# A change to a kernel

A Trainium2 kernel in raw Bass. Each change is traced through the code before it is run; then its result is given, and at the end why.

## The inputs

From the reference program:

~~~python
kernel_name = 'mk_xattn_ffn_d1_seqx_r4_6fd75a'
~~~

The reference program's inputs, by name, type and shape:

~~~text
x: float32 [1, 2048, 256]
ctx_1024: float32 [1, 1601, 256]
mask_BxS2_bk0: bool [1, 1601]
L0_xattn_ln_x_g: float32 [256]
L0_xattn_ln_x_b: float32 [256]
L0_xattn_ln_l_g: float32 [256]
L0_xattn_ln_l_b: float32 [256]
L0_xattn_q_gamma: float32 [64]
L0_xattn_k_gamma: float32 [64]
L0_xattn_W_q: float32 [256, 256]
L0_xattn_W_kv: float32 [256, 512]
L0_xattn_W_out: float32 [256, 256]
L0_xattn_b_out: float32 [256]
L0_ffn_w1: float32 [1024, 256]
L0_ffn_conv_w: float32 [1024, 1, 3]
L0_ffn_conv_b: float32 [1024]
L0_ffn_w2: float32 [256, 1024]
~~~

## The kernel

This version passes the check below. Parts that the changes do not touch are left out, as marked.

~~~python
from contextlib import ExitStack
import numpy as np
import concourse.bass as bass
from concourse import mybir
ALU = mybir.AluOpType
ACT = mybir.ActivationFunctionType
AX = mybir.AxisListType
F32 = mybir.dt.float32
F16 = mybir.dt.float16
BF16 = mybir.dt.bfloat16
I32 = mybir.dt.int32
# ... lines 12 to 17 stand in the diff
MASKED = -60000.0
SAFE = 78.0
SHIFT = -4.0
SHRINK = 1.0 - 0.75 / 256.0
class Chain:
    def __init__(self, engine, sem, before=0, passed=None):
        self.engine, self.sem, self.before, self.n, self.passed = engine, sem, before, 0, passed
    def __call__(self, instruction):
        self.n += 1
        instruction.then_inc(self.sem, 1)
        self.engine.wait_ge(self.sem, self.before + self.n)
        if self.passed is not None:
            self.engine.sem_inc(self.passed, 1)
# ... lines 31 to 35 left out
):
    S, D = x.shape[1], x.shape[2]
# ... lines 38 to 40 left out
    H = INNER // DH
    HID = w1.shape[0]
    T = S // P
    KD = D // P
    J = HID // P
# ... lines 46 to 49 left out
    NT = 2 * (XP + CP)
    QUAD = 4
# ... lines 52 to 54 left out
    NCH = S // CHUNK
    SUB = CHUNK // P
    VW = 2 * DH + 1
# ... lines 58 to 65 stand in the diff
    crow = ctx_in.rearrange("a s d -> (a s) d")
    es = ExitStack()
    with es:
        def sb(name, shape, dt):
            return es.enter_context(nc.sbuf_tensor(name, shape, dt))
        def sem(name):
            return es.enter_context(nc.semaphore(name))
        sc = [es.enter_context(nc.psum_tensor(f"sc{i}", [P, 2, 512], F32)) for i in range(2)]
        heads = es.enter_context(nc.psum_tensor("heads", [P, 2, 512], F32))
        bx = es.enter_context(nc.psum_tensor("bx", [P, 512], F32))
        by = es.enter_context(nc.psum_tensor("by", [P, 512], F32))
        bank = [sc[0][:, 0, :], sc[0][:, 1, :], sc[1][:, 0, :], sc[1][:, 1, :], heads[:, 0, :], heads[:, 1, :], bx[:, :], by[:, :]]
        xs = sb("xs", [P, NT, D], F32)
# ... lines 79 to 90 left out
        w1t = sb("w1t", [P, KD, HID], F16)
        w2t = sb("w2t", [P, J, D], F16)
        ident = sb("ident", [P, P], F32)
        ident16 = sb("ident16", [P, P], F16)
        ones = sb("ones", [P, P], F32)
# ... lines 96 to 99 left out
        cw = sb("cw", [P, J, 3], F32)
        cb = sb("cb", [P, J], F32)
# ... lines 102 to 106 left out
        wmean = sb("wmean", [P, 4], F32)
        st = sb("st", [P, 2, 6], F32)
        mv = sb("mv", [P, 2, 2], F32)
        rs = sb("rs", [P, 4, 2], F32)
        ss = sb("ss", [P, 3, 2 * 2 * H], F32)
        rec = sb("rec", [P, 2, SUB], F32)
        fst = sb("fst", [P, 2, 6], F32)
# ... lines 114 to 120 stand in the diff
            at[0] += words
            assert at[0] <= arena.shape[1]
            return arena[:, at[0] - words:at[0]]
        wqkv = view(KD * 3 * INNER).rearrange("p (k n) -> p k n", k=KD)
        z = view(2 * D).rearrange("p (t d) -> p t d", t=2)
# ... lines 126 to 134 left out
        xd = view(KD * 2 * (S + 2) // 2).bitcast(F16).rearrange("p (k e c) -> p k e c", k=KD, e=2)
# ... lines 136 to 140 left out
        kqs = prob[:, 0, 0, :].bitcast(F16).rearrange("p (e c) -> p e c", e=2)
        mqs = prob[:, 0, 1, :]
        mrow = strip[:, :]
        shrow = strip[:, :].bitcast(F16).rearrange("p (h c) -> p h c", h=H)
        w1raw = xs[:, T + J:T + 2 * J, :].rearrange("p j d -> p (j d)")
# ... lines 146 to 160 stand in the diff
            count_ready scale_ready limit_ready max_ps max_step max_taken qst_ready kq_ready shift_col shift_ps
            shift_ready mrow_ready mcol_ps kb_ready stats_step rstd_step rstd_ready z_ready zt_ready
            lnt_ready proj_ready raw_ready vhi_ready vlo_ready sq_ready ss_ready rms_ready qkn_ready
# ... lines 164 to 172 stand in the diff
        scores_ready = [sem(f"scores_ready{j}") for j in range(QUAD)]
        exp_done = [sem(f"exp_done{j}") for j in range(QUAD)]
# ... lines 175 to 177 left out
        stored = [sem(f"stored{i}") for i in range(2)]
        block = es.enter_context(nc.Block())
        pq = bank[0].rearrange("p (t g c) -> p t g c", t=2, g=HP)
        zt = bank[1].rearrange("p (k t c) -> p k t c", k=KD, t=2)
# ... lines 182 to 195 stand in the diff
        def quads_of(engine):
            engine.wait_ge(s["count_ready"], 1)
            return engine.value_load(counti[64:65, 0:1], min_val=1, max_val=CP // 2) + XP // 2
        def unsafe(engine):
            engine.wait_ge(s["limit_ready"], 1)
            return engine.value_load(counti[64:65, 1:2], min_val=0, max_val=1)
        def projections(engine, turn):
# ... lines 203 to 214 left out
            with engine.If(nq > XP // 2 + 1):
                with engine.Fori(XP // 2, nq - 1) as n:
                    turn(n * 2, 0, C, C, C, C)
                    turn(n * 2 + 1, 1, C, C, C, C)
# ... lines 219 to 234 stand in the diff
            sp.dma_start(wqkv[:, :, 0:INNER], w_q.rearrange("(k p) n -> p k n", p=P)).then_inc(s["w_proj"], 16)
            sp.dma_start(wqkv[:, :, INNER:3 * INNER], w_kv.rearrange("(k p) n -> p k n", p=P)).then_inc(s["w_proj"], 16)
            for n in range(1, XP):
                sp.dma_start(xs[:, 2 * n:2 * n + 2, :], xt[:, 2 * n:2 * n + 2, :]).then_inc(d_x[n], 16)
# ... lines 239 to 246 left out
            sp.dma_start(xs[0:CREST, T + 2 * CFULL, :], crow[0:CREST, :]).then_inc(d_c[CFULL], 16)
            sp.dma_start(wout[:, :, :], w_out.rearrange("(k p) n -> p k n", p=P)).then_inc(s["w_rest"], 16)
            with nc.allow_non_contiguous_dma(reason="a few hundred numbers, one per partition"):
                sp.dma_start(cw[:, :, :], conv_w.rearrange("(j p) a t -> p j (a t)", p=P)).then_inc(s["w_rest"], 16)
                sp.dma_start(cb[:, :], conv_b.rearrange("(j p) -> p j", p=P)).then_inc(s["w_rest"], 16)
                sp.dma_start(bout[:, :], b_out.rearrange("(a d) -> a d", a=1).to_broadcast([P, D])).then_inc(s["w_rest"], 16)
            for d in d_x + d_c:
                sp.wait_ge(d, 16)
                sp.sem_inc(s["pairs_in"], 1)
            nq = quads_of(sp)
            def stage_keys(g, n, i, first=False):
                for pr in range(2):
                    if not first:
                        wait(sp, scores_ready[2 * pr + 1], n)
                        sp.sem_inc(s["passed"], 1)
                    sp.dma_start(kst[:, pr, :, :, :], kk[:, g, bass.ds(i * QUAD + 2 * pr, 2), :, :]).then_inc(k_staged[pr], 16)
# ... lines 263 to 272 left out
            sp.sem_inc(s["passed"], 1)
            sp.wait_ge(s["z_ready"], nq * 2 + 1)
            sp.sem_inc(s["passed"], 1)
            sp.dma_start(w1raw.rearrange("p (j d) -> p j d", j=J), w1.rearrange("(j p) d -> p j d", p=P)).then_inc(s["w_ffn"], 16)
            sp.dma_start(w2raw.rearrange("p (k n) -> p k n", k=KD), w2.rearrange("(k p) n -> p k n", p=P)).then_inc(s["w_ffn"], 16)
# ... lines 278 to 284 left out
            with sp.Fori(1, nq) as i:
                stage_keys(0, nq * ((NCH - 1) * HP) + i, i)
# ... lines 287 to 303 stand in the diff
            g.memset(ident[:], 0.0).then_inc(s["ident_ready"], 1)
            pool.wait_ge(s["ident_ready"], 1)
            g.affine_select(out=ident[:], in_=ident[:], compare_op=ALU.not_equal, fill=1.0, base=0,
                            pattern=[[-1, P]], channel_multiplier=1).then_inc(s["ident_ready"], 1)
            pool.wait_ge(s["ident_ready"], 2)
            g.tensor_copy(ident16[:], ident[:]).then_inc(s["ident_ready"], 1)
# ... lines 310 to 316 stand in the diff
                pool.sem_inc(s["passed"], 1)
                step = Chain(pool, s["rstd_step"], n * 6, s["passed"])
                step(g.tensor_scalar(rs[:, 0, :], mv[:, :, 1], LN_EPS, None, ALU.add))
                dst = 3 if kind == "context" else 1
                step(g.tensor_tensor(rs[:, dst, :], rs[:, 0, :], halves[:, 0:2], ALU.pow))
                if kind == "latent":
# ... lines 323 to 326 left out
                    g.tensor_tensor(rs[:, 3, :], rs[:, 2, :], rs[:, 1, :], ALU.mult).then_inc(s["rstd_ready"], 1)
                else:
                    pool.sem_inc(s["rstd_step"], 4)
                    pool.sem_inc(s["rstd_ready"], 1)
# ... lines 331 to 335 left out
            def turn(i, par, a, b, c, d):
                if a:
                    norm_scale(i + 3, a)
                if c:
                    heads_scale(i + 1, 0 if c == "latent" else H)
            nq = projections(pool, turn)
            def copy_heads(b):
                wait(pool, "ot_ps", b)
                g.tensor_copy(ost, att[:, bass.ds(b * 2, 2), :]).then_inc(s["ost_ready"], 1)
            def prep_scale(b):
                pool.wait_ge(s["prep_step"], 4 * b + 4)
                pool.sem_inc(s["passed"], 1)
                step = Chain(pool, s["rstd2_step"], b, s["passed"])
                step(g.tensor_scalar(frs[:, 0, :], fmv[:, :, 1], LN_EPS, None, ALU.add))
                g.tensor_tensor(frs[:, 1, :], frs[:, 0, :], halves[:, 0:2], ALU.pow).then_inc(s["rstd2_ready"], 1)
            def add_bias(b):
                xb = xs[:, bass.ds(b * 2, 2), :]
                g.tensor_tensor(xb, xb, bout[:, :].rearrange("p (a d) -> p a d", a=1).to_broadcast([P, 2, D]), ALU.add).then_inc(s["xb_ready"], 1)
# ... lines 354 to 357 left out
            with pool.Fori(0, NCH - 1) as c:
                for hp in range(HP):
                    b = c * HP + hp
                    if hp == 0:
                        pool.wait_ge(s["heads_done"], c * HP + HP)
# ... lines 363 to 394 stand in the diff
            e.memset(xs[:, T + 2 * CFULL:NT, :], 0.0)
            e.memset(mu8[64:65, :], 0).then_inc(s["zero_ready"], 1)
# ... lines 397 to 402 left out
            def count_context():
                dve.wait_ge(s["mask_in"], 16 * (CFULL + 1))
                step = Chain(dve, s["count_step"], 1)
# ... lines 406 to 410 left out
                e.tensor_scalar(mrow[64:65, T * P:NT * P], mu8[64:65, :], -MASKED, MASKED + SHIFT,
                                ALU.mult, ALU.add).then_inc(s["mrow_ready"], 1)
            def key_bias():
                dve.wait_ge(s["mcol_ps"], 1)
                e.tensor_copy(kb[:, T:NT], bx[:, 0:NT - T]).then_inc(s["kb_ready"], 1)
            def gamma_product():
                dve.wait_ge(s["w_norm"], 16 * 10)
                step = Chain(dve, s["scale_ready"], 0)
# ... lines 419 to 434 left out
                dve.sem_inc(s["passed"], 1)
# ... lines 436 to 439 left out
                    dve.sem_inc(s["passed"], 1)
# ... lines 441 to 448 left out
            def squares(n, g0):
                wait(dve, "sq_ready", n + 1)
                step = Chain(dve, s["ss_ready"], 2 * n)
# ... lines 452 to 478 left out
            def turn(i, par, a, b, c, d):
# ... lines 480 to 513 left out
                                dve.sem_inc(s["passed"], 1)
# ... lines 515 to 529 left out
            def weights_summed(n):
                dve.wait_ge(s["w_ffn"], 32)
                half = (w1raw, w2raw)[n // 2][:, n % 2 * (HID * D // P // 2):(n % 2 + 1) * (HID * D // P // 2)]
# ... lines 533 to 544 left out
            def weights_mean():
                dve.wait_ge(s["wsum_ps"], 1)
                step = Chain(dve, s["wmean_step"], 0)
                step(e.tensor_reduce(wmean[:, 2:4], bx[:, 0:4].rearrange("p (w n) -> p w n", w=2), AX.X, ALU.add))
                step(e.tensor_scalar(wmean[:, 0:2], wmean[:, 2:4], 1.0 / (HID * D), QUANT_EPS, ALU.mult, ALU.max))
                e.reciprocal(wmean[:, 2:4], wmean[:, 0:2]).then_inc(s["wmean_ready"], 2)
                dve.wait_ge(s["w_rest"], 64)
                e.tensor_scalar(cw[:, :, :], cw[:, :, :], wmean[:, 0:1], None, ALU.mult)
            def remainder(n, j):
                dve.wait_ge(exp_done[j], n + 1)
                e.scalar_tensor_tensor(out=rest[:, j, :, :], in0=prob[:, j, :, :], scalar=SHRINK, in1=probh[:, j, :, :],
                                       op0=ALU.mult, op1=ALU.subtract).then_inc(rest_ready[j], 1)
# ... lines 557 to 560 left out
            def sums_inverted(v):
                dve.wait_ge(s["out_ready"], v + 1)
                e.reciprocal(rec[:, :, :], wide[:, :, :, DH]).then_inc(s["rec_step"], 1)
            def heads_weighed(v, c, hp):
                dst = att[:, bass.ds(c * SUB, SUB), hp * 2 * DH:(hp + 1) * 2 * DH].rearrange("p s (e d) -> p e s d", e=2)
                dve.wait_ge(s["rec_step"], v + 1)
                dve.sem_inc(s["passed"], 1)
# ... lines 568 to 571 left out
            def first_quad(n, v, c, hp):
                remainder(n, 0)
                sums_inverted(v)
# ... lines 575 to 585 stand in the diff
                return xs[:, bass.ds(b * 2 + t, 1), :].rearrange("p a d -> p (a d)")
            def add_attention(b):
                dve.wait_ge(s["y_ps"], b + 1)
                e.tensor_tensor(pair_of_tiles(b), rows_bank(b)[1].rearrange("p (t d) -> p t d", t=2), pair_of_tiles(b), ALU.add).then_inc(s["x1_ready"], 1)
            def row_stats(b):
                dve.wait_ge(s["x1_ready"], b + 1)
                dve.sem_inc(s["passed"], 1)
                for t in range(2):
                    e.bn_stats(fst[:, t, :], tile_of(b, t)).then_inc(s["prep_step"], 1)
            def row_moments(b):
                dve.wait_ge(s["prep_step"], 4 * b + 2)
                dve.sem_inc(s["passed"], 1)
                for t in range(2):
                    e.bn_aggr(fmv[:, t, :], fst[:, t, :]).then_inc(s["prep_step"], 1)
            def row_normed(b):
                dve.wait_ge(s["rstd2_ready"], b + 1)
                dve.sem_inc(s["passed"], 1)
                for t in range(2):
                    last = e.tensor_scalar(y[:, t, :], tile_of(b, t), fmv[:, t, 0:1], frs[:, 1, t:t + 1], ALU.subtract, ALU.mult)
                last.then_inc(s["row_step"], 1)
            def row_largest(b):
                dve.wait_ge(s["row_step"], 7 * b + 1)
                e.tensor_reduce(fq[:, 0, :], y, AX.X, ALU.max, apply_absolute_value=True).then_inc(s["row_step"], 1)
            def row_scale(b):
                dve.wait_ge(s["row_step"], 7 * b + 2)
                e.tensor_scalar(fq[:, 1, :], fq[:, 0, :], QUANT_EPS, 1.0 / 127.0, ALU.max, ALU.mult).then_inc(s["row_step"], 1)
            def row_inverse(b):
                dve.wait_ge(s["row_step"], 7 * b + 3)
                e.reciprocal(fq[:, 2, :], fq[:, 1, :]).then_inc(s["row_step"], 1)
            def row_rounded(b):
                dve.wait_ge(s["row_step"], 7 * b + 4)
                dve.sem_inc(s["passed"], 1)
                for t in range(2):
                    last = e.tensor_scalar(y[:, t, :], y[:, t, :], fq[:, 2, t:t + 1], ROUND, ALU.mult, ALU.add)
                last.then_inc(s["row_step"], 1)
            def row_scaled_back(b):
                dve.wait_ge(s["row_step"], 7 * b + 5)
                dve.sem_inc(s["passed"], 1)
                for t in range(2):
                    last = e.tensor_scalar(y[:, t, :], y[:, t, :], ROUND, fq[:, 1, t:t + 1], ALU.subtract, ALU.mult)
                last.then_inc(s["row_step"], 1)
            def row_high(b):
                dve.wait_ge(s["row_step"], 7 * b + 6)
                wait(dve, "xd_ps", b)
                e.tensor_copy(dq16[:, 0, :, :], y).then_inc(s["row_step"], 1)
            def row_low(b):
                dve.wait_ge(s["row_step"], 7 * b + 7)
                e.tensor_tensor(dq16[:, 1, :, :], y, dq16[:, 0, :, :], ALU.subtract).then_inc(s["dq_ready"], 1)
# ... lines 634 to 657 left out
            with dve.Fori(0, NCH - 1) as c:
                for hp in range(HP):
# ... lines 660 to 679 left out
                    row_high(b)
                    row_low(b)
                    for j in range(1, QUAD):
                        remainder(first + nq - 1, j)
# ... lines 684 to 772 stand in the diff
            with nc.allow_non_contiguous_dma(reason="a few hundred numbers, one per partition"):
                for i, (gain, bias) in enumerate(((ln_l_g, ln_l_b), (ln_x_g, ln_x_b))):
                    act.dma_start(lng[:, i, :, 0], gain.rearrange("(k p) -> p k", p=P)).then_inc(s["w_norm"], 16)
                    act.dma_start(lng[:, i, :, 1], bias.rearrange("(k p) -> p k", p=P)).then_inc(s["w_norm"], 16)
# ... lines 777 to 781 left out
            act.wait_ge(s["consts"], 1)
# ... lines 783 to 789 left out
            def gains(n, kind):
                wait(act, "zt_ready", n + 1)
                wait(act, "proj_ready", n)
                for k in range(KD):
                    last = a_.activation(lnt[:, k, :, :], zt[:, k, :, :], ACT.Identity,
                                         scale=lng[:, kind, k, 0:1], bias=lng[:, kind, k, 1:2])
# ... lines 796 to 809 left out
            def turn(i, par, a, b, c, d):
                if d:
                    k_high(i)
                if d == "latent":
                    q_high(i)
                if b:
                    g0 = 0 if b == "latent" else H
                    wait(act, "qkn_ready", i + 1)
                    evacuate(i + 2, g0, par)
                    square(i + 2, g0, par)
                    v_high(i + 2)
                if a:
                    gains(i + 3, 0 if a == "latent" else 1)
                if isinstance(i, int) and i == -1:
                    act.wait_ge(s["scale_ready"], 2)
# ... lines 825 to 832 left out
                act.sem_inc(s["passed"], 1)
# ... lines 834 to 837 left out
            def heads_t(b):
                act.wait_ge(s["ot_ps"], b + 1)
                a_.activation(ot.rearrange("p t k c -> p (t k c)"), rows_bank(b)[0], ACT.Copy).then_inc(s["ot_ready"], 1)
            def rows_t(b):
                act.wait_ge(s["xd_ps"], b + 1)
                for t in range(2):
                    last = a_.activation(xd[:, :, :, bass.ds(b * 2 * P + t * P + 1, P)],
                                         rows_bank(b)[0].bitcast(F16).rearrange("p (t k e c) -> p t k e c", t=2, k=KD, e=2)[:, t, :, :, :], ACT.Copy)
                last.then_inc(s["xd_ready"], 1)
# ... lines 847 to 857 left out
            with act.Fori(0, NCH - 1) as c:
                for hp in range(HP):
# ... lines 860 to 862 left out
                    for j in range(QUAD):
                        exponential(first + 1, 1, j)
                        if j == 1:
                            heads_t(b)
# ... lines 867 to 915 stand in the diff
                wait(pe, "lnt_ready", n)
                for k in range(KD):
                    for t in range(2):
                        last = t_.transpose(zt[:, k, t, :], z[:, t, k * P:(k + 1) * P], ident[:, :])
# ... lines 920 to 950 left out
            def turn(i, par, a, b, c, d):
                if d:
                    transpose_qk(i, d)
                if b:
                    project(i + 2, b)
                if a:
                    transpose_z(i + 3)
                if isinstance(i, int) and i == XP - 3:
                    mask_columns()
# ... lines 960 to 964 left out
            def transpose_weights(w):
# ... lines 966 to 969 left out
                for j in range(J):
                    for k in range(KD):
                        if w == 0:
                            half, col, src = k, j, j * D + k * P
                        else:
                            half, col, src = j // 4, (j % 4) * KD + k, k * HID + j * P
# ... lines 976 to 982 left out
                pe.sem_inc(s["passed"], 1)
                pe.wait_ge(s["vlo_ready"], nq * 2)
                pe.sem_inc(s["passed"], 1)
# ... lines 986 to 991 left out
                        pe.sem_inc(s["passed"], 1)
# ... lines 993 to 997 left out
                                pe.sem_inc(s["passed"], 1)
# ... lines 999 to 1007 left out
                    pe.sem_inc(s["passed"], 1)
                if j % 2 == 0:
                    pe.wait_ge(k_staged[j // 2], n * 16 + 16)
                    pe.sem_inc(s["passed"], 1)
                wait(pe, exp_done[(j + 2) % QUAD], n + j // 2)
                pe.sem_inc(s["passed"], 1)
# ... lines 1014 to 1023 left out
            def values(hp, n, i, j, first, last_tile):
                pe.wait_ge(rest_ready[j], n + 1)
                for eh in range(2):
                    row = vt[:, bass.ds(i * (QUAD * H) + j * H + hp * 2 + eh, 1), :].rearrange("p a n -> p (a n)")
# ... lines 1028 to 1050 left out
            def transpose_heads(b):
                pe.wait_ge(s["ost_ready"], b + 1)
                if not isinstance(b, int) or b < NB - 2:
                    wait(pe, "xd_ready", b)
                for t in range(2):
                    for k in range(KD):
                        last = t_.transpose(rows_bank(b)[0][:, (t * KD + k) * P:(t * KD + k + 1) * P], ost[:, t, k * P:(k + 1) * P], ident[:, :])
                last.then_inc(s["ot_ps"], 1)
            def out_project(b):
                pe.wait_ge(s["ot_ready"], b + 1)
                wait(pe, "x1_ready", b)
                for t in range(2):
                    for k in range(KD):
                        last = t_.matmul(rows_bank(b)[1][:, t * D:(t + 1) * D], ot[:, t, k, :], wout[:, k, :], start=(k == 0), stop=(k == KD - 1))
# ... lines 1065 to 1072 stand in the diff
                            at_ = ((t * KD + k) * 2 + w) * P
                            last = t_.transpose(rows_bank(b)[0].bitcast(F16)[:, at_:at_ + P], dq16[:, w, t, k * P:(k + 1) * P], ident16[:, :])
                last.then_inc(s["xd_ps"], 1)
# ... lines 1076 to 1110 left out
                largest_scores()
                attention(True)
# ... lines 1113 to 1177 stand in the diff
def kernel(**inputs):
    import numpy as np
# ... lines 1180 to 1192 left out
~~~

## The check

Each version is built for the chip and then run in the instruction-level simulator with its race detector on. The run must end, and the outputs must be finite and agree with the reference within bounds. A version can fail by a data race, a semaphore race, a deadlock, NaN or inf, wrong values, a read of memory that it has not written, or a refusal by the build. The simulator fills memory that was never written with NaN and refuses most reads of bytes that still belong to an earlier tile. The race detector takes semaphore waits and drains, with what follows from them, as order. Queue order serves between TensorE's matmuls and transposes, except in the row-tile case below; on another engine it does not order a compute instruction's write after an earlier compute instruction's read, whatever the distance. It also counts as data races, when nothing orders them, two engines on one PSUM bank and 32-partition quadrant, reads included; two matmuls from different row tiles of one tiling mode into one bank and quadrant; and two Pool instructions in which different Q7 cores both read or both write the same 16 partitions, the cores being counted from each operand's start partition. A wait on an engine's compute instruction covers its earlier compute instructions. Most reads of SBUF or PSUM bytes last written under another tensor's name are refused, padding included.

## Change 1, to the kernel above

~~~diff
--- before.py
+++ after.py
@@ -12,6 +12,8 @@
 U8 = mybir.dt.uint8
 P = 128
 ROUND = 12582912.0
+HALF_AT = 1536.0
+ROUND_HALF = ROUND + float(np.array([HALF_AT], np.float16).view(np.uint16)[0])
 LN_EPS = 1e-5
 RMS_EPS = 1e-8
 QUANT_EPS = 1e-5
@@ -58,8 +60,9 @@
     BT = 2
     BC = BT * P
     NB = T // BT
-    JR = 2
-    ROUNDS = J // JR
+    FB = 4 * P
+    NF = S // FB
+    FT = FB // P
     assert CREST <= P and H == 4 and KD == 2 and DH == 64 and NT == 2 * T and XP == CP == 8 and SUB == H
     xt = x.rearrange("a (t p) d -> p (a t) d", p=P)
     outt = out.rearrange("a (t p) d -> p (a t) d", p=P)
@@ -114,7 +117,9 @@
         fmv = sb("fmv", [P, 2, 2], F32)
         frs = sb("frs", [P, 2, 2], F32)
         fq = sb("fq", [P, 3, 2], F32)
-        fu = sb("fu", [P, 4, BT], F32)
+        fu = sb("fu", [P, 4, FT], F32)
+        edges = sb("edges", [P, J, 2], F32)
+        shifts = sb("shifts", [P, 2], F32)
         arena = sb("arena", [P, 11268], F32)
         at = [0]
         def view(words):
@@ -146,15 +151,10 @@
         w2raw = cbuf[:, 0:KD * HID]
         wq16 = [cbuf[:, KD * HID:KD * HID + J * D // 2].bitcast(F16), w1raw[:, 0:J * D // 2].bitcast(F16)]
         kkf = kk[:, :, :, :, :].rearrange("p g t e c -> p (g t e c)").bitcast(F32)
-        ct = [kkf[:, n * J * BC:(n + 1) * J * BC].rearrange("p (j c) -> p j c", j=J) for n in range(2)]
-        u = [kkf[:, (2 + n) * J * BC:(3 + n) * J * BC].rearrange("p (j c) -> p j c", j=J) for n in range(2)]
+        ct = [kkf[:, n * J * FB:(n + 1) * J * FB].rearrange("p (j c) -> p j c", j=J) for n in range(2)]
         qf = qq[:, :, :, :].rearrange("p e g s -> p (e g s)").bitcast(F32)
-        rt = [qf[:, n * JR * BC:(n + 1) * JR * BC].rearrange("p (j c) -> p j c", j=JR) for n in range(ROUNDS)]
-        uq = qf[:, J * BC:J * BC + J * BC // 2].bitcast(F16).rearrange("p (j c) -> p j c", j=J)
-        after_uq = J * BC + J * BC // 2
-        umx = qf[:, after_uq:after_uq + BC]
-        diag = qf[:, after_uq + BC:after_uq + 2 * BC]
-        bs = qf[:, after_uq + 2 * BC:after_uq + 3 * BC]
+        uf = [qf[:, n * HID:(n + 1) * HID] for n in range(2)]
+        uq = [qf[:, 2 * HID + n * HID // 2:2 * HID + (n + 1) * HID // 2].bitcast(F16) for n in range(2)]
         ores = [cbuf[:, (2 + n) * BT * D:(3 + n) * BT * D].rearrange("p (t d) -> p t d", t=BT) for n in range(2)]
         probh = arena[:, 0:QUAD * 2 * CHUNK].bitcast(BF16).rearrange("p (k e c two) -> p k e c two", k=QUAD, e=2, two=2)[:, :, :, :, 1]
         names = """w_norm w_rest w_proj mask_in w_ffn pairs_in ident_ready consts zero_ready count_step
@@ -164,9 +164,8 @@
             qkt_ready kh_ready kl_ready qh_ready ql_ready wabs_ready wsum_ps wmean_step
             wmean_ready wround_ready wclip_ready wq_ready wt_ps wt_ready out_ready rec_step
             heads_done ost_ready ot_ps ot_ready y_ps xb_ready x1_ready prep_step rstd2_step
-            rstd2_ready dq_ready xd_ps xd_ready h_ps tap_ready left_ready ct_ready tanh_ready
-            u_ready row_step umax_ready umt_ps bs_ready scaled_ready diag_step diag_ready scale_ps
-            uq_ready o_ps res_ready edge_done passed""".split()
+            rstd2_ready dq_ready xd_ps xd_ready h_ps edge_ps center_ready left_ready taps_done edge_step edge_done
+            u_ready row_step ut_ps scale_step scale_back uscale_ready uf_ready uqt_ps uq_ready o_ps res_ready pad_done passed""".split()
         s = {n: sem(n) for n in names}
         d_x = [sem(f"x_in{i}") for i in range(XP)]
         d_c = [sem(f"c_in{i}") for i in range(CFULL + 1)]
@@ -182,14 +181,13 @@
         pqk = [bank[2], bank[3]]
         pv = bank[4].rearrange("p (t h d) -> p t h d", t=2, h=H)
         pk = bank[5].rearrange("p (t g c) -> p t g c", t=2, g=HP)
-        bh = [[bank[0], bank[1]], [bank[2], bank[3]]]
-        row_banks = [(bx[:, :], by[:, :]), (bank[4], bank[5])]
+        hb = [bank[2], bank[3], bank[6]]
+        ut = [sc[0][:, :, :].rearrange("p b c -> p (b c)"), heads[:, :, :].rearrange("p b c -> p (b c)")]
+        uqt = [t[:, 0:512].bitcast(F16) for t in ut]
+        ob, eb = bank[7][:, 0:D], bank[7][:, D:D + 2 * J].rearrange("p (j e) -> p j e", e=2)
+        row_banks = [(bx[:, :], by[:, :]), (bank[0], bank[1]), (bank[4], bank[5])]
         def rows_bank(b):
-            return row_banks[isinstance(b, int) and b >= NB - 2]
-        def last_rows(m):
-            return NB - 2 + m + 2 if isinstance(m, int) and m < 0 else None
-        def rows_ending(m):
-            return last_rows(m - 1) if isinstance(m, int) and m > -2 else None
+            return row_banks[max(0, b - NB + 3) if isinstance(b, int) else 0]
         def wait(engine, name, value):
             if not isinstance(value, int) or value > 0:
                 engine.wait_ge(s[name] if isinstance(name, str) else name, value)
@@ -219,16 +217,6 @@
             turn(nq * 2 - 2, 0, None, None, C, C)
             turn(nq * 2 - 1, 1, None, None, None, C)
             return nq
-        def blocks(engine, turn):
-            turn(-2, 0, True, False, False)
-            turn(-1, 1, True, True, False)
-            turn(0, 0, True, True, True)
-            turn(1, 1, True, True, True)
-            with engine.Fori(0, NB // 2 - 2) as i:
-                turn(i * 2 + 2, 0, True, True, True)
-                turn(i * 2 + 3, 1, True, True, True)
-            turn(NB - 2, 0, False, True, True)
-            turn(NB - 1, 1, False, False, True)
         @block.sync
         def _(sp):
             sp.dma_start(xs[:, 0:2, :], xt[:, 0:2, :]).then_inc(d_x[0], 16)
@@ -287,17 +275,11 @@
             stage_keys(1, nq * ((NCH - 1) * HP + 1), 0)
             with sp.Fori(1, nq) as i:
                 stage_keys(1, nq * ((NCH - 1) * HP + 1) + i, i)
-            sp.sem_inc(stored[1], 16)
-            sp.sem_inc(s["res_ready"], 1)
-            def store(n, par):
-                sp.wait_ge(s["res_ready"], n + 2)
-                sp.sem_inc(s["passed"], 1)
-                sp.dma_start(outt[:, bass.ds(n * BT, BT), :], ores[par]).then_inc(stored[par], 16)
-            with sp.Fori(0, NB // 2) as i:
-                store(i * 2, 0)
-                store(i * 2 + 1, 1)
-            sp.wait_ge(stored[0], 16 * NB // 2)
-            sp.wait_ge(stored[1], 16 * NB // 2 + 16)
+            for n in range(NB):
+                sp.wait_ge(s["res_ready"], n * BT + BT)
+                sp.dma_start(outt[:, n * BT:(n + 1) * BT, :], ores[n % 2]).then_inc(stored[n % 2], 16)
+            for par in range(2):
+                sp.wait_ge(stored[par], 16 * (NB // 2))
         @block.gpsimd
         def _(pool):
             g = nc.gpsimd
@@ -310,7 +292,9 @@
             g.memset(halves[:], -0.5).then_inc(s["consts"], 1)
             g.memset(ones[:], 1.0).then_inc(s["consts"], 1)
             g.memset(one16[:], 1.0).then_inc(s["consts"], 1)
-            pool.wait_ge(s["consts"], 3)
+            g.memset(shifts[:, 0:1], ROUND_HALF).then_inc(s["consts"], 1)
+            g.memset(shifts[:, 1:2], -HALF_AT).then_inc(s["consts"], 1)
+            pool.wait_ge(s["consts"], 5)
             def norm_scale(n, kind):
                 wait(pool, "stats_step", 4 * n + 4)
                 wait(pool, "z_ready", n)
@@ -363,32 +347,9 @@
                     copy_heads(b)
                     prep_scale(b)
             pool.wait_ge(s["heads_done"], NCH * HP)
-            def add_right(n, par, r):
-                pool.wait_ge(s["left_ready"], n * ROUNDS + r + 1)
-                part = ct[par][:, r * JR:(r + 1) * JR, :]
-                g.tensor_tensor(part, part, rt[r], ALU.add).then_inc(s["ct_ready"], 1)
-            def scaled(m, par):
-                pool.wait_ge(s["bs_ready"], m + 1)
-                g.tensor_tensor(u[par], u[par], bs.rearrange("p (a c) -> p a c", a=1).to_broadcast([P, J, BC]),
-                                ALU.mult).then_inc(s["scaled_ready"], 1)
-            def turn(m, par, a, b, c):
-                row = last_rows(m)
-                if row == NB - 2:
-                    copy_heads(row)
-                if a:
-                    add_right(m + 2, par, 0)
-                if a:
-                    add_right(m + 2, par, 1)
-                if row:
-                    prep_scale(row)
-                if row == NB - 2:
-                    copy_heads(row + 1)
-                if c and not (isinstance(m, int) and m == NB - 1):
-                    scaled(m, par)
-                if a:
-                    add_right(m + 2, par, 2)
-                    add_right(m + 2, par, 3)
-            blocks(pool, turn)
+            for row in range(NB - 2, NB):
+                copy_heads(row)
+                prep_scale(row)
         @block.vector
         def _(dve):
             e = nc.vector
@@ -575,11 +536,6 @@
                 heads_weighed(v, c, hp)
                 for j in range(1, QUAD):
                     remainder(n, j)
-            def tile_at(n, t):
-                before = xs[:, :, :].rearrange("p t d -> p (t d)")
-                if isinstance(n, int):
-                    return before[:, (n - BT + t) * D:(n - BT + t + 1) * D]
-                return before[:, bass.ds(n * D - (BT - t) * D, D)]
             def pair_of_tiles(b):
                 return xs[:, bass.ds(b * 2, 2), :]
             def tile_of(b, t):
@@ -684,89 +640,69 @@
             sums_inverted(NCH * HP - 1)
             heads_weighed(NCH * HP - 1, NCH - 1, HP - 1)
             e.memset(xd[:, :, :, 0:1], 0.0)
-            e.memset(xd[:, :, :, S + 1:S + 2], 0.0).then_inc(s["edge_done"], 1)
-            def left(n, par, r):
-                dve.wait_ge(s["tap_ready"], n * ROUNDS + r + 1)
-                for j in range(JR):
-                    jj = r * JR + j
-                    last = e.scalar_tensor_tensor(out=ct[par][:, jj, :], in0=bh[r % 2][j][:, 0:BC], scalar=cw[:, jj, 0:1],
-                                                  in1=ct[par][:, jj, :], op0=ALU.mult, op1=ALU.add)
-                last.then_inc(s["left_ready"], 1)
-            def largest(m, par):
-                dve.wait_ge(s["u_ready"], m + 1)
-                wait(dve, "umt_ps", m)
-                e.tensor_reduce(umx, u[par].rearrange("p j c -> p c j"), AX.X, ALU.max,
-                                apply_absolute_value=True).then_inc(s["umax_ready"], 1)
-            def scales(m):
-                dve.wait_ge(s["umt_ps"], m + 1)
-                step = Chain(dve, s["diag_step"], 3 * m)
-                step(e.tensor_reduce(fu[:, 0, :], bx[:, 0:BC].rearrange("p (t c) -> p t c", t=BT), AX.X, ALU.max))
-                step(e.tensor_scalar(fu[:, 1, :], fu[:, 0, :], 0.5, QUANT_EPS, ALU.mult, ALU.max))
-                step(e.reciprocal(fu[:, 2, :], fu[:, 1, :]))
-                for t in range(BT):
-                    last = e.tensor_scalar(diag[:, t * P:(t + 1) * P], ident[:, :], fu[:, 2, t:t + 1], 0.5 * 127.0, ALU.mult, ALU.mult)
-                last.then_inc(s["diag_ready"], 1)
-            def silu(n, par):
-                dve.wait_ge(s["tanh_ready"], n + 1)
-                e.scalar_tensor_tensor(out=u[par], in0=u[par], scalar=1.0, in1=ct[par],
-                                       op0=ALU.add, op1=ALU.mult).then_inc(s["u_ready"], 1)
-            def rounded(n, par):
-                dve.wait_ge(s["scaled_ready"], n)
-                dve.wait_ge(s["res_ready"], n)
-                e.tensor_scalar(fu[:, 3, :], fu[:, 1, :], wmean[:, 1:2], 1.0 / 127.0, ALU.mult, ALU.mult)
-                e.tensor_scalar(uq, u[par], ROUND, ROUND, ALU.add, ALU.subtract).then_inc(s["uq_ready"], 1)
-            def result(n, par):
-                dve.wait_ge(s["o_ps"], n)
-                dve.wait_ge(s["uq_ready"], n)
-                dve.wait_ge(stored[par], (n >> 1) * 16)
-                for t in range(BT):
-                    last = e.scalar_tensor_tensor(out=ores[par][:, t, :], in0=by[:, t * D:(t + 1) * D], scalar=fu[:, 3, t:t + 1],
-                                                  in1=tile_at(n * BT, t), op0=ALU.mult, op1=ALU.add)
-                last.then_inc(s["res_ready"], 1)
-            def turn(m, par, a, b, c):
-                lag = c and (not isinstance(m, int) or m > 0)
-                if a:
-                    left(m + 2, par, 0)
-                final = isinstance(m, int) and m == NB - 1
-                if lag and not final:
-                    rounded(m, 1 - par)
-                if c:
-                    largest(m, par)
-                if final:
-                    rounded(m, 1 - par)
-                if a:
-                    left(m + 2, par, 1)
-                if c:
-                    scales(m)
-                row = last_rows(m)
-                if row:
-                    add_attention(row)
-                    row_stats(row)
-                    row_moments(row)
-                if a:
-                    left(m + 2, par, 2)
-                if b:
-                    silu(m + 1, 1 - par)
-                if a:
-                    left(m + 2, par, 3)
-                if row:
-                    row_normed(row)
-                    row_largest(row)
-                    row_scale(row)
-                    row_inverse(row)
-                    row_rounded(row)
-                    row_scaled_back(row)
-                    row_high(row)
-                    row_low(row)
-                if final:
-                    dve.wait_ge(s["scale_ps"], m + 1)
-                    e.tensor_tensor(u[par], u[par], bx[:, BC:2 * BC].rearrange("p (a c) -> p a c", a=1).to_broadcast([P, J, BC]),
-                                    ALU.mult).then_inc(s["scaled_ready"], 1)
-                if lag:
-                    result(m, 1 - par)
-            blocks(dve, turn)
-            rounded(NB, 1)
-            result(NB, 1)
+            e.memset(xd[:, :, :, S + 1:S + 2], 0.0).then_inc(s["pad_done"], 1)
+            def outer_taps(n, j0):
+                for j in range(j0, j0 + 2):
+                    dve.wait_ge(s["center_ready"], n * J + j + 1)
+                    c = ct[n % 2][:, j, 1:FB]
+                    e.scalar_tensor_tensor(out=c, in0=hb[(n * J + j) % 3][:, 0:FB - 1], scalar=cw[:, j, 0:1], in1=c,
+                                           op0=ALU.mult, op1=ALU.add).then_inc(s["left_ready"], 1)
+                for j in range(j0, j0 + 2):
+                    dve.wait_ge(s["left_ready"], n * J + j + 1)
+                    c = ct[n % 2][:, j, 0:FB - 1]
+                    e.scalar_tensor_tensor(out=c, in0=hb[(n * J + j) % 3][:, 1:FB], scalar=cw[:, j, 2:3], in1=c,
+                                           op0=ALU.mult, op1=ALU.add).then_inc(s["taps_done"], 1)
+            def edge_taps(n, half):
+                js = slice(half * J // 2, (half + 1) * J // 2)
+                if half == 0:
+                    dve.wait_ge(s["edge_ps"], n + 1)
+                    e.tensor_tensor(edges[:, :, :], eb, cw[:, :, 0:3:2], ALU.mult).then_inc(s["edge_step"], 1)
+                    dve.wait_ge(s["edge_step"], n + 1)
+                dve.wait_ge(s["taps_done"], n * J + (half + 1) * J // 2)
+                c = ct[n % 2][:, js, 0:FB:FB - 1]
+                e.tensor_tensor(c, c, edges[:, js, :], ALU.add).then_inc(s["edge_done"], 1)
+            def largest(n, t):
+                m = n * FT + t
+                dve.wait_ge(s["ut_ps"], m + 1)
+                e.tensor_reduce(fu[:, 0, t:t + 1], ut[t % 2], AX.X, ALU.max, apply_absolute_value=True).then_inc(s["scale_step"], 1)
+                dve.wait_ge(s["scale_step"], 2 * m + 1)
+                e.tensor_scalar(fu[:, 1, t:t + 1], fu[:, 0, t:t + 1], QUANT_EPS, 1.0 / 127.0, ALU.max, ALU.mult).then_inc(s["scale_step"], 1)
+                dve.wait_ge(s["scale_step"], 2 * m + 2)
+                e.reciprocal(fu[:, 2, t:t + 1], fu[:, 1, t:t + 1]).then_inc(s["uscale_ready"], 1)
+            def result(n, t):
+                m = n * FT + t
+                e.tensor_tensor(fu[:, 3, t:t + 1], fu[:, 1, t:t + 1], wmean[:, 1:2], ALU.mult).then_inc(s["scale_back"], 1)
+                dve.wait_ge(s["scale_back"], m + 1)
+                dve.wait_ge(s["o_ps"], m + 1)
+                wait(dve, stored[m // BT % 2], m // BT // 2 * 16)
+                e.scalar_tensor_tensor(out=ores[m // BT % 2][:, m % BT, :], in0=ob, scalar=fu[:, 3, t:t + 1], in1=xs[:, m, :],
+                                       op0=ALU.mult, op1=ALU.add).then_inc(s["res_ready"], 1)
+            def row_begun(b):
+                add_attention(b)
+                row_stats(b)
+                row_moments(b)
+            def row_quantized(b):
+                row_normed(b)
+                row_largest(b)
+                row_scale(b)
+                row_inverse(b)
+                row_rounded(b)
+                row_scaled_back(b)
+                row_high(b)
+                row_low(b)
+            for n in range(NF + 1):
+                for k in range(FT):
+                    if n < NF:
+                        outer_taps(n, 2 * k)
+                        if k % 2:
+                            edge_taps(n, k // 2)
+                    if n == 0:
+                        (row_quantized if k % 2 else row_begun)(NB - 2 + k // 2)
+                    else:
+                        largest(n - 1, k)
+                        if n > 1 or k > 0:
+                            result(n - 1 - (k == 0), (k - 1) % FT)
+            result(NF - 1, FT - 1)
         @block.scalar
         def _(act):
             a_ = nc.scalar
@@ -867,49 +803,51 @@
                     with act.Fori(2, nq) as i:
                         exponentials(first + i, i)
                     rows_t(b)
-            def taps(m, par, r):
-                n = m + 2
-                act.wait_ge(s["h_ps"], n * ROUNDS + r + 1)
-                if r == 0:
-                    wait(act, "u_ready", m + 1)
-                wait(act, "ct_ready", m * ROUNDS + ROUNDS + 1 + r)
-                for j in range(JR):
-                    jj = r * JR + j
-                    a_.activation(ct[par][:, jj, :], bh[r % 2][j][:, 1:BC + 1], ACT.Identity, scale=cw[:, jj, 1:2], bias=cb[:, jj:jj + 1])
-                    last = a_.activation(rt[r][:, j, :], bh[r % 2][j][:, 2:BC + 2], ACT.Copy, scale=cw[:, jj, 2:3])
-                last.then_inc(s["tap_ready"], 1)
-            def tanh(m, par):
-                act.wait_ge(s["ct_ready"], m * ROUNDS + 2 * ROUNDS)
-                wait(act, "uq_ready", m)
-                a_.activation(u[par], ct[par], ACT.Tanh, scale=0.5).then_inc(s["tanh_ready"], 1)
-            def broadcast(m):
-                act.wait_ge(s["scale_ps"], m + 1)
-                wait(act, "scaled_ready", m)
-                a_.activation(bs, bx[:, BC:2 * BC], ACT.Copy).then_inc(s["bs_ready"], 1)
-            def turn(m, par, a, b, c):
-                row = last_rows(m)
-                if a:
-                    taps(m, par, 0)
-                if row:
-                    heads_t(row)
-                if a:
-                    taps(m, par, 1)
-                if rows_ending(m):
-                    rows_t(rows_ending(m))
-                if b:
-                    tanh(m, 1 - par)
-                if a:
-                    taps(m, par, 2)
-                if c and not (isinstance(m, int) and m == NB - 1):
-                    broadcast(m)
-                if a:
-                    taps(m, par, 3)
-            blocks(act, turn)
+            def center(n, j):
+                act.wait_ge(s["h_ps"], n * J + j + 1)
+                if n > 1:
+                    act.wait_ge(s["ut_ps"], (n - 1) * FT)
+                a_.activation(ct[n % 2][:, j, :], hb[(n * J + j) % 3], ACT.Identity, scale=cw[:, j, 1:2],
+                              bias=cb[:, j:j + 1]).then_inc(s["center_ready"], 1)
+            def silu(n, half):
+                act.wait_ge(s["edge_done"], 2 * n + half + 1)
+                c = ct[n % 2][:, half * J // 2:(half + 1) * J // 2, :]
+                a_.activation(c, c, ACT.Silu).then_inc(s["u_ready"], 1)
+            def quantize(n, t):
+                m = n * FT + t
+                act.wait_ge(s["uscale_ready"], m + 1)
+                wait(act, "uqt_ps", m - 1)
+                a_.activation(uf[t % 2], ut[t % 2], ACT.Identity, scale=fu[:, 2, t:t + 1], bias=shifts[:, 0:1]).then_inc(s["uf_ready"], 1)
+            def whole(n, t):
+                m = n * FT + t
+                act.wait_ge(s["uqt_ps"], m + 1)
+                wait(act, "o_ps", m - 1)
+                a_.activation(uq[t % 2], uqt[t % 2], ACT.Identity, bias=shifts[:, 1:2]).then_inc(s["uq_ready"], 1)
+            center(0, 0)
+            center(0, 1)
+            for n in range(NF + 1):
+                if n > 0:
+                    silu(n - 1, 1)
+                    if n > 1:
+                        whole(n - 2, FT - 1)
+                for k in range(FT):
+                    if k == 2 and n < NF:
+                        silu(n, 0)
+                    for j in range(2 * k + 2, 2 * k + 4):
+                        if n + j // J < NF:
+                            center(n + j // J, j % J)
+                    if n == 0:
+                        (rows_t if k % 2 else heads_t)(NB - 2 + k // 2)
+                    else:
+                        if k > 0:
+                            whole(n - 1, k - 1)
+                        quantize(n - 1, k)
+            whole(NF - 1, FT - 1)
         @block.tensor
         def _(pe):
             t_ = nc.tensor
             pe.wait_ge(s["ident_ready"], 3)
-            pe.wait_ge(s["consts"], 3)
+            pe.wait_ge(s["consts"], 5)
             pe.wait_ge(s["w_proj"], 32)
             def transpose_z(n):
                 wait(pe, "z_ready", n + 1)
@@ -1065,8 +1003,6 @@
                 last.then_inc(s["y_ps"], 1)
             def transpose_rows(b):
                 pe.wait_ge(s["dq_ready"], b + 1)
-                if isinstance(b, int) and b >= NB - 2:
-                    pe.wait_ge(s["xd_ready"], b)
                 for t in range(2):
                     for k in range(KD):
                         for w in range(2):
@@ -1113,65 +1049,77 @@
             with pe.Else():
                 attention(False)
             pe.wait_ge(s["xd_ready"], NB - 2)
-            pe.wait_ge(s["edge_done"], 1)
+            pe.wait_ge(s["pad_done"], 1)
             pe.wait_ge(s["heads_done"], NCH * HP)
-            def hidden(m, r):
-                n = m + 2
-                if not isinstance(m, int) or m > 0:
-                    pe.wait_ge(s["xd_ready"], NB)
-                wait(pe, "left_ready", m * ROUNDS + 2 * ROUNDS - 1 + r)
-                for j in range(JR):
-                    jj = r * JR + j
+            def hidden(n, j):
+                m = n * J + j
+                pe.wait_ge(s["xd_ready"], min(NB - 2, 2 * n + 2) if n < NF - 1 else NB)
+                wait(pe, "taps_done", m - 2)
+                q = 0
+                for k in range(KD):
+                    for w in range(2):
+                        last = t_.matmul(hb[m % 3], w1t[:, k, j * P:(j + 1) * P], xd[:, k, w, n * FB + 1:n * FB + 1 + FB],
+                                         start=(q == 0), stop=(q == 3))
+                        q += 1
+                last.then_inc(s["h_ps"], 1)
+            def hidden_edges(n):
+                pe.wait_ge(s["xd_ready"], min(NB, 2 * n + 3))
+                wait(pe, "res_ready", (n - 1) * FT)
+                for j in range(J):
                     q = 0
                     for k in range(KD):
                         for w in range(2):
-                            last = t_.matmul(bh[r % 2][j][:, 0:BC + 2], w1t[:, k, jj * P:(jj + 1) * P],
-                                             xd[:, k, w, bass.ds(n * BC, BC + 2)], start=(q == 0), stop=(q == 3))
+                            last = t_.matmul(eb[:, j, :], w1t[:, k, j * P:(j + 1) * P], xd[:, k, w, n * FB:n * FB + FB + 2:FB + 1],
+                                             start=(q == 0), stop=(q == 3))
                             q += 1
-                last.then_inc(s["h_ps"], 1)
+                last.then_inc(s["edge_ps"], 1)
+            def tokens_first(n, t):
+                m = n * FT + t
+                pe.wait_ge(s["u_ready"], 2 * n + 2)
+                wait(pe, "uq_ready", m - 1)
+                for j in range(J):
+                    last = t_.transpose(ut[t % 2][:, j * P:(j + 1) * P], ct[n % 2][:, j, t * P:(t + 1) * P], ident[:, :])
+                last.then_inc(s["ut_ps"], 1)
+            def hidden_first(n, t):
+                m = n * FT + t
+                pe.wait_ge(s["uf_ready"], m + 1)
+                for j in range(J):
+                    last = t_.transpose(uqt[t % 2][:, j * P:(j + 1) * P], uf[t % 2].bitcast(F16)[:, 2 * j * P:2 * (j + 1) * P:2], ident16[:, :])
+                last.then_inc(s["uqt_ps"], 1)
             def second_product(n, t):
-                pe.wait_ge(s["uq_ready"], n)
+                m = n * FT + t
+                pe.wait_ge(s["uq_ready"], m + 1)
+                wait(pe, "res_ready", m)
+                pe.wait_ge(s["edge_step"], min(NF, n + 2))
                 for j in range(J):
-                    last = t_.matmul(by[:, t * D:(t + 1) * D], uq[:, j, t * P:(t + 1) * P], w2t[:, j, :],
-                                     start=(j == 0), stop=(j == J - 1))
-                if t == BT - 1:
-                    last.then_inc(s["o_ps"], 1)
-            def turn(m, par, a, b, c):
-                lag = c and (not isinstance(m, int) or m > 0)
-                row = last_rows(m)
-                if a:
-                    hidden(m, 0)
-                if row:
-                    transpose_heads(row)
-                if a:
-                    hidden(m, 1)
-                if row:
-                    out_project(row)
-                if rows_ending(m):
-                    transpose_rows(rows_ending(m))
-                if a:
-                    hidden(m, 2)
-                final = isinstance(m, int) and m == NB - 1
-                if lag and not final:
-                    second_product(m, 0)
-                if c:
-                    pe.wait_ge(s["umax_ready"], m + 1)
-                    wait(pe, "bs_ready", m)
-                    for t in range(BT):
-                        last = t_.transpose(bx[:, t * P:(t + 1) * P], umx[:, t * P:(t + 1) * P], ident[:, :])
-                    last.then_inc(s["umt_ps"], 1)
-                if final:
-                    second_product(m, 0)
-                if a:
-                    hidden(m, 3)
-                if c:
-                    pe.wait_ge(s["diag_ready"], m + 1)
-                    t_.matmul(bx[:, BC:2 * BC], ones[:, :], diag, start=True, stop=True).then_inc(s["scale_ps"], 1)
-                if lag:
-                    second_product(m, 1)
-            blocks(pe, turn)
-            second_product(NB, 0)
-            second_product(NB, 1)
+                    last = t_.matmul(ob, uq[t % 2][:, j * P:(j + 1) * P], w2t[:, j, :], start=(j == 0), stop=(j == J - 1))
+                last.then_inc(s["o_ps"], 1)
+            hidden(0, 0)
+            hidden(0, 1)
+            hidden(0, 2)
+            for n in range(NF + 1):
+                for k in range(FT):
+                    if n == 0:
+                        (out_project if k % 2 else transpose_heads)(NB - 2 + k // 2)
+                        if k == 2:
+                            transpose_rows(NB - 2)
+                    else:
+                        tokens_first(n - 1, k)
+                        if k > 0:
+                            hidden_first(n - 1, k - 1)
+                    for j in range(2 * k + 3, 2 * k + 5):
+                        if n + j // J < NF:
+                            hidden(n + j // J, j % J)
+                        if j == 5 and n < NF:
+                            hidden_edges(n)
+                    if n > 0:
+                        if k > 0:
+                            second_product(n - 1, k - 1)
+                if n == 0:
+                    transpose_rows(NB - 1)
+                else:
+                    hidden_first(n - 1, FT - 1)
+                    second_product(n - 1, FT - 1)
 _INS = ["x", "ctx_1024", "mask_BxS2_bk0", "L0_xattn_ln_x_g", "L0_xattn_ln_x_b", "L0_xattn_ln_l_g",
         "L0_xattn_ln_l_b", "L0_xattn_q_gamma", "L0_xattn_k_gamma", "L0_xattn_W_q", "L0_xattn_W_kv",
         "L0_xattn_W_out", "L0_xattn_b_out", "L0_ffn_w1", "L0_ffn_conv_w", "L0_ffn_conv_b", "L0_ffn_w2"]
~~~

### Trace

1. Hunks in order.
 - Header: adds `HALF_AT` and `ROUND_HALF`.
 - Sizes: FB=512, NF=4 and FT=4 (S=2048, J=8, NB=8) replace JR and ROUNDS.
 - SBUF: `fu` becomes [P,4,4]; `edges` and `shifts` are new.
 - Views: `ct` covers `kkf`, and `uf`/`uq` sit in `qf`.
 - Semaphores: new set for the last phase.
 - Banks: `hb` = 2, 3, 6; `ut` = 0+1 and 4+5; `ob`/`eb` in bank 7; `row_banks` gains a third pair.
 - `blocks` goes. SP stores without priming. Pool adds two memsets and loses its FFN work. DVE, ACT and PE get static loops.

2. Views. `ct` needs 2*8*512 = 8192 words, and the old four views were 4*8*256 = 8192. `qf` now ends at 2048+1024 = 3072 words against 3840 before. Both fit. SBUF growth is about a hundred bytes. Semaphores: ten names go and eleven come, so one more.

3. Rounding. fp16 1536 has bits 25*1024+512 = 26112. `ROUND_HALF` = 12609024 is exact in fp32, and spacing there is 1. `uf` has bits 0x4B400000+26112+q, so its low half is fp16 1536+q, exact for |q| ≤ 127. `uf[...].bitcast(F16)[:, 2*j*P:2*(j+1)*P:2]` takes the low halves. `whole` adds -1536 and gives q. Scale: `fu1` = max(amax, eps)/127 and `fu3` = `fu1`*`wmean[:,1:2]`. The old (tanh+1)*h was 2*silu with 0.5 factors, so the algebra agrees.

4. Convolution columns. `hidden(n,j)` reads xd columns n*512+1 to n*512+512. The left tap fills 1..511 from hb 0..510, and the right tap 0..510 from 1..511. Edges: `n*FB:n*FB+FB+2:FB+1` gives n*512 and n*512+513 (n=3: 1536 and the pad 2049). `0:FB:FB-1` gives 0 and 511; `cw[:, :, 0:3:2]` gives taps 0 and 2. Each column receives its taps once.

5. Is xd present? `hidden` waits for xd_ready 2, 4, 6, 8 for n = 0..3. `hidden_edges` waits for 3, 5, 7, 8: token 512 is in block 2, token 1536 in block 6. Pads are covered by `pad_done`.

6. Bank reuse in hb. Product m overwrites product m-3; `wait(pe, "taps_done", m - 2)` means taps of m-3 are done, and those waited for `center_ready`. Bank 6 was last read by `rows_t(5)`, covered by xd_ready 6. Banks 2 and 3 are covered by heads_done.

7. Removed xd_ready wait in `transpose_rows`. `rows_bank` gives pair 1 for row 6 and pair 2 for row 7. Row 6 rows go to bank 0 after `out_project(6)` waited for ot_ready. Row 7 uses bank 4. Nothing of another row is overwritten. `heads_t(7)` overwrites `ot` after ot_ps 8, issued on PE after `out_project(6)`; TensorE matmuls complete in program order.

8. Does `tokens_first(0,0)` hit live banks 0/1? It waits for u_ready 2, set by `silu(0,1)`, which follows `rows_t(7)` on ACT. That silu waits for edge_done 2, after both `add_attention` calls on DVE. Closed, for banks 4/5 too.

9. ut cycle. DVE reads after ut_ps; ACT `quantize` after uscale_ready; PE `hidden_first` after uf_ready m+1; ACT `whole` after uqt_ps m+1. `tokens_first(m)` waits for uq_ready m-1, so `whole(m-2)` is done. `uf` reuse waits for uqt_ps m-1, `uq` reuse for o_ps m-1. No two engines share a bank.

10. Bank 7 holds `ob` and `eb`. The Trainium skill's PSUM page says two engines on one bank and quadrant collide whatever the columns. `second_product(n,t)` waits for edge_step min(4,n+2): `hidden_edges(n+1)` was issued at k=1 just before, and its DVE read must finish. `hidden_edges(n)` waits for res_ready (n-1)*4, so `result(n-2,3)` is done. For n=1 that is no wait, but no `ob` read exists and the edge-0 read precedes u_ready 2, which PE waited for. That page also warns of `start` clearing a neighbour group's bits; each group here completes before the next opens.

11. DVE write after its own read. `edges` rewritten for n=1: before it, `largest(0,0)` waited for ut_ps 1, which follows u_ready 2 and edge_done 2. `fu[:,3,t]` rewritten four tiles later: `result(m+1)` waited for o_ps m+2, and that product waited for res_ready m+1. `fu[:,1,t]`: the scale_back wait covers both readers. `fu[:,2,t]`: ut_ps m+5 follows uq_ready m+3, after `quantize(m)`. All ordered.

12. ct reuse. `center(2,j)` waits for ut_ps 4, which is `tokens_first(0,3)`. That in turn follows every tap and silu of ct[0].

13. Deadlock, n=0. PE: products 0-2, heads(6), products 3 and 4 (taps 1, 2). DVE taps 0 and 1 need centres 0 and 1. ACT: centres 2 and 3, then heads_t(6). PE out_project(6) frees DVE `row_begun(6)`; DVE taps 2 and 3 free products 5 and 6. `row_quantized(6)` needs Pool's prep_scale(6), then transpose_rows(6) at k=2 frees ACT's rows_t(6). Pool's copy_heads(7) needs ot_ps 7, already given. k=3: out_project(7) needs heads_t(7), which needs product 7 (taps 5). DVE `row_begun(7)` waits after taps 4 and 5. No cycle.

14. Deadlock, n=1, k=2..3. `center(2,0)` needs ut_ps 4 and h_ps 17. Product 16 needs taps 14, from DVE k=2 before `result(0,1)`. `tokens_first(0,3)` needs uq_ready 2 from ACT k=2. second_product(0,2) needs whole(0,2) after `center(2,1)`, whose product 17 precedes it on PE. second_product(0,3) needs whole(0,3) at the head of ACT n=2, after silu(1,1), edge_done 4. Advances.

15. Last trip n=4: no products; edge_step min(4,5)=4 is reached at n=3. `result(2,3)` at k=0, `result(3,3)` after the loop: 16 increments of res_ready.

16. Stores. SP waits for 2, 4, ..., 16. `result` for m=4 waits for stored[0] 16, already required before the next DMA on that semaphore, so no two are in flight on it. Final waits 64 each match four stores.

17. Operand rules. Each DVE instruction has at most one PSUM input; fp16 transposes write fp16 at unit step and even count; `ob` and `hb` stay in one bank; Pool touches no PSUM. `shifts` is written before consts 5, which PE awaits, and h_ps carries that to ACT. Silu is a listed function. Whether `y`, `dq16` or `att` overlap `kk` stands in unprinted lines; the old code already wrote those words during rows 6 and 7.

18. Weighing: no fault found. The riskiest new access is the shared bank 7, closed by `pe.wait_ge(s["edge_step"], min(NF, n + 2))` and the res_ready waits. The forecast is that the version passes.

Verdict before the run: it passes the check (chance of passing: 80 in 100).

### Result

The version passed the check. It also gave the right result on a Trainium2 chip.

## Why change 1 passed

A near version failed with a data race:

~~~text
PsumBankConflict: PSUM bank conflict (core 0): PE WRITE(by) and the earlier DVE READ(by) both use PSUM bank 7, partitions 0-31, and nothing orders them: the earlier instruction is DVE instruction #522 and engine PE is only synchronized with DVE instructions through #521.
Prior Instruction I-2406 : DVE TensorTensor wait:S[edge_ps]>=2 out=[dt.float32@edges_set:[[16, 128], [1, 8]]] in=[dt.float32@by_set+256:[[512, 128], [1, 8]], dt.float32@cw_set:[[24, 128], [3, 4], [2, 2]]] op=AluOpType.mult  update:S[edge_step]++1
[cut]
~~~

From that version to this one:

~~~diff
--- before.py
+++ after.py
@@ -655,7 +655,8 @@
             def edge_taps(n, half):
                 js = slice(half * J // 2, (half + 1) * J // 2)
-                dve.wait_ge(s["edge_ps"], n + 1)
-                e.tensor_tensor(edges[:, js, :], eb[:, js, :], cw[:, js, 0:3:2], ALU.mult).then_inc(s["edge_step"], 1)
-                dve.wait_ge(s["edge_step"], 2 * n + half + 1)
+                if half == 0:
+                    dve.wait_ge(s["edge_ps"], n + 1)
+                    e.tensor_tensor(edges[:, :, :], eb, cw[:, :, 0:3:2], ALU.mult).then_inc(s["edge_step"], 1)
+                    dve.wait_ge(s["edge_step"], n + 1)
                 dve.wait_ge(s["taps_done"], n * J + (half + 1) * J // 2)
                 c = ct[n % 2][:, js, 0:FB:FB - 1]
@@ -1064,5 +1065,5 @@
             def hidden_edges(n):
                 pe.wait_ge(s["xd_ready"], min(NB, 2 * n + 3))
-                wait(pe, "edge_step", 2 * n)
+                wait(pe, "res_ready", (n - 1) * FT)
                 for j in range(J):
                     q = 0
@@ -1090,4 +1091,5 @@
                 pe.wait_ge(s["uq_ready"], m + 1)
                 wait(pe, "res_ready", m)
+                pe.wait_ge(s["edge_step"], min(NF, n + 2))
                 for j in range(J):
                     last = t_.matmul(ob, uq[t % 2][:, j * P:(j + 1) * P], w2t[:, j, :], start=(j == 0), stop=(j == J - 1))
@@ -1109,5 +1111,5 @@
                         if n + j // J < NF:
                             hidden(n + j // J, j % J)
-                        if j == 3 and n < NF:
+                        if j == 5 and n < NF:
                             hidden_edges(n)
                     if n > 0:
~~~

The easiest place to break is PSUM bank 7. It holds `ob`, which PE writes in `second_product` and DVE reads in `result`. It also holds `eb`, which PE writes in `hidden_edges` and DVE reads in `edge_taps`. The PSUM page and the checker both forbid two engines on one bank and quadrant at once, even in different columns.

Both directions are closed. `pe.wait_ge(s["edge_step"], min(NF, n + 2))` makes the first product of segment 0 wait for 2, which is DVE's read of the edges of segment 1. `wait(pe, "res_ready", (n - 1) * FT)` makes `hidden_edges(2)` wait for 4, the end of `result(0, 3)`.

In the near version the DVE TensorTensor with `edge_ps>=2` reads eight numbers at `by_set+256`, the first half of the edges of segment 1. PE was synchronized only through DVE #521, and the read is #522. The message does not name the PE write. It is likely `second_product(0, 0)`, whose printed waits then were `uq_ready` and `res_ready`, neither implying that read.

The split read also left its second half until k = 3, after more products. Here one instruction reads all 16 numbers at k = 1. `hidden_edges` follows product 5, which needs three `taps_done` counts of its segment. DVE supplies these before it waits for `edge_ps`, so the added wait closes no cycle.

The trace in hindsight. The forecast was right. Step 10 decided it: it names the shared bank, both waits and the unguarded `hidden_edges(1)`, where `u_ready` 2 covers the edge-0 read. Steps 13 and 14 find no cycle in the parts that they trace, n=0 and n=1 at k=2..3. Step 17 left the overlap of `y`, `dq16` and `att` with `kk` to unprinted lines, and step 6 leans on `heads_done`, whose increment is not printed. The simulator pass settles both doubts for the checker. The chip run gave the right result separately.

To carry over. When two products with different readers are packed into one PSUM bank, check that each PE write to either part waits for the other engine's last read of both parts, and that this read is reached without needing that write.
